# A change to a kernel

A Trainium2 kernel in raw Bass. Each change is traced through the code before it is run; then its result is given, and at the end why.

## The inputs

From the reference program:

~~~python
kernel_name = 'mk_xattn_ffn_d1_seqx_r2_7a18c0'
~~~

The reference program's inputs, by name, type and shape:

~~~text
x: float32 [16, 512, 512]
ctx_1024: float32 [16, 77, 512]
mask_Bx1xSxS2_ik0: int32 [16, 1, 512, 77]
L0_xattn_w_q: float32 [512, 512]
L0_xattn_b_q: float32 [512]
L0_xattn_w_k: float32 [512, 512]
L0_xattn_b_k: float32 [512]
L0_xattn_w_v: float32 [512, 512]
L0_xattn_b_v: float32 [512]
L0_xattn_w_out: float32 [512, 512]
L0_xattn_b_out: float32 [512]
L0_ffn_ln_gamma: float32 [512]
L0_ffn_ln_beta: float32 [512]
L0_ffn_fc1_q: int32 [512, 2048]
L0_ffn_fc1_scales: float32 [4, 2048]
L0_ffn_fc1_bias: float32 [2048]
L0_ffn_fc2_q: int32 [2048, 512]
L0_ffn_fc2_scales: float32 [16, 512]
L0_ffn_fc2_bias: float32 [512]
~~~

## The kernel

This version passes the check below. Parts that the changes do not touch are left out, as marked.

~~~python
from contextlib import ExitStack
import concourse.bass as bass
from concourse import mybir
F32 = mybir.dt.float32
F32R = mybir.dt.float32r
I32 = mybir.dt.int32
ALU = mybir.AluOpType
ACT = mybir.ActivationFunctionType
AX = mybir.AxisListType
P = 128
HI, LO = 0, 1
PASSES = ((HI, HI), (HI, LO), (LO, HI))
BATCH, SEQ, DM = 16, 512, 512
KEYS = 77
HEADS, DK = 16, 32
# ... lines 16 to 18 left out
SCALE = float(DK) ** -0.5
MASKED = -1.0e30
TT = SEQ // P
KT = DM // P
HG = P // DK
GK = HG * KEYS
NF = FF // P
CUTS = (0, 103, 206, GK)
CTX = BATCH * KEYS
CHUNK_B = 4
CHUNK = CHUNK_B * KEYS
LAST = BATCH - 1
def value_pieces():
    out = []
    for t in range(3):
        for j in range(HG):
            a, b = max(CUTS[t], j * KEYS), min(CUTS[t + 1], (j + 1) * KEYS)
            if a < b:
                out.append((t, a - CUTS[t], a - j * KEYS, b - a, j))
    return out
def wait(eng, sem, value):
    if isinstance(value, int) and value <= 0:
        return
    eng.wait_ge(sem, value)
# ... lines 43 to 46 left out
def keys_and_values(nc, outer, ctxT, wT, b_k, b_v, k_dram, v_dram, w_q, w_o, k_diag, v_diag):
# ... lines 48 to 50 left out
    with ExitStack() as ctx:
        def sb(name, shape, dt=F32):
            return ctx.enter_context(nc.sbuf_tensor(name, shape, dt))
        def sem(name):
            return ctx.enter_context(nc.semaphore(name))
        raw = [sb(f"w_raw{i}", [P, KT, DM]) for i in range(2)]
# ... lines 57 to 61 left out
        bv = sb("bv_row", [P, DM])
        k_out = [sb(f"k_out{i}", [P, 2, CHUNK], F32R) for i in range(2)]
        v32 = [sb(f"v32_{i}", [P, DM]) for i in range(2)]
# ... lines 65 to 70 stand in the diff
        w_hi, w_lo = sem("kv_w_hi"), sem("kv_w_lo")
        c_hi, c_lo = sem("ctx_hi"), sem("ctx_lo")
        full = sem("kv_full")
        k_hi, k_lo = sem("k_hi"), sem("k_lo")
        v_sum, v_hi, v_lo = sem("v_sum"), sem("v_hi"), sem("v_lo")
        k_kept = [sem(f"k_kept{i}") for i in range(2)]
        v_kept = [sem(f"v_kept{i}") for i in range(2)]
# ... lines 78 to 80 left out
        def _(sp):
            def load_w(i):
                sp.dma_start(raw[i % 2][:, :, :], wT[i].rearrange("(k p) n -> p k n", p=P)).then_inc(w_in[i], 16)
# ... lines 84 to 90 left out
            sp.dma_start(bv[:, :], b_v.partition_broadcast(P)).then_inc(bias_in, 16)
# ... lines 92 to 96 left out
            for i in range(2, 4):
                sp.wait_ge(w_lo, i - 1)
                load_w(i)
            for n in range(NK):
                c, g = n // KT, n % KT
                sp.wait_ge(k_lo, n + 1)
                for part in (HI, LO):
                    sp.dma_start(
                        k_dram[c * CHUNK_B:(c + 1) * CHUNK_B, :, part, g, :].rearrange("b p k -> p b k").bitcast(F32),
                        k_out[n % 2][:, part, :].rearrange("p (b k) -> p b k", k=KEYS).bitcast(F32),
# ... lines 107 to 117 left out
            nc.gpsimd.memset(k_diag[:, :, :, :].bitcast(F32), 0.0)
            nc.gpsimd.memset(v_diag[:, :, :, :, :].bitcast(F32), 0.0)
        @block.scalar
# ... lines 121 to 127 stand in the diff
                                     ACT.Copy).then_inc(c_hi, 1)
            hi_w(0)
            hi_ctx(0)
# ... lines 131 to 135 left out
            for n in range(NK):
# ... lines 137 to 140 left out
                nc.scalar.activation(k_out[n % 2][:, HI, :], bank[n % 4][:, 0:CHUNK], ACT.Identity,
                                     bias=bk[:, g:g + 1]).then_inc(k_hi, 1)
                if n in (4, 8):
                    hi_w(1 + n // 4)
            for r, (row, rows) in enumerate(ROWS):
                act.wait_ge(v_sum, r + 1)
                if r >= 2:
                    act.wait_ge(v_kept[r % 2], 16 * (r // 2))
                nc.scalar.activation(v_out[r % 2][0:rows, HI, :], v32[r % 2][0:rows, :], ACT.Copy).then_inc(v_hi, 1)
        @block.vector
# ... lines 151 to 158 stand in the diff
                nc.vector.tensor_tensor(ctx_s[:, LO, :, cols], ctx_raw[c % 2][:, :, :],
                                        ctx_s[:, HI, :, cols].bitcast(F32), ALU.subtract).then_inc(c_lo, 1)
            lo_w(0)
# ... lines 162 to 166 left out
            for n in range(NK):
                g = n % KT
                dve.wait_ge(k_hi, n + 1)
                nc.vector.scalar_tensor_tensor(
                    out=k_out[n % 2][:, LO, :], in0=bank[n % 4][:, 0:CHUNK], scalar=bk[:, g:g + 1],
                    in1=k_out[n % 2][:, HI, :].bitcast(F32), op0=ALU.add, op1=ALU.subtract).then_inc(k_lo, 1)
                if n in (4, 8):
                    lo_w(1 + n // 4)
            def lo_v(r):
                rows = ROWS[r][1]
                dve.wait_ge(v_hi, r + 1)
                nc.vector.tensor_tensor(v_out[r % 2][0:rows, LO, :], v32[r % 2][0:rows, :],
                                        v_out[r % 2][0:rows, HI, :].bitcast(F32), ALU.subtract).then_inc(v_lo, 1)
            for r, (row, rows) in enumerate(ROWS):
                dve.wait_ge(full, NK + r + 1)
                wait(dve, v_lo, r - 1)
# ... lines 183 to 188 left out
        def _(pe):
            for n in range(NK):
                c, g = n // KT, n % KT
                if n == 0:
                    pe.wait_ge(w_lo, 1)
# ... lines 194 to 203 left out
            pe.wait_ge(w_lo, 2)
            for r, (row, rows) in enumerate(ROWS):
# ... lines 206 to 209 left out
                for i, (s, m) in enumerate(PASSES):
                    for k in range(KT):
                        mm = nc.tensor.matmul(bank[(NK + r) % 4][0:rows, :], ctx_s[:, s, k, row:row + rows],
                                              w_v[:, m, k, :],
# ... lines 214 to 225 stand in the diff
PER_SEQ = 16
def ordinal(what, b):
    if isinstance(b, int):
# ... lines 229 to 233 left out
def attention(nc, x, mask, b_q, b_o, ident_dram, k_dram, v_dram, x2_dram, w_q, w_o, k_diag, v_diag):
    with ExitStack() as ctx:
        def sb(name, shape, dt=F32):
            return ctx.enter_context(nc.sbuf_tensor(name, shape, dt))
# ... lines 238 to 243 stand in the diff
        stats = sb("stats", [P, TT, 6])
        mv = sb("mv", [P, TT, 2])
        var_eps = sb("var_eps", [P, TT])
        neg_mean = sb("neg_mean", [P, TT])
        rstd = sb("rstd", [P, TT])
        shift = sb("shift", [P, TT])
        minus_half = sb("minus_half", [P, TT])
        carrier = sb("carrier", [P, 2])
# ... lines 252 to 258 stand in the diff
        aT = sb("aT", [P, 2, 2, KT, SEQ], F32R)
        res = sb("res", [P, TT, DM])
        mask_sb = sb("mask_sb", [P, 2, TT, KEYS], I32)
        bias = sb("bias", [P, 2, TT, KEYS])
# ... lines 263 to 265 left out
        const_in = sem("const_in")
        x_in = sem("x_in")
        mask_in, k_in, v_in = ([sem(f"{n}{i}") for i in range(2)] for n in ("mask_in", "k_in", "v_in"))
        res_in = [sem(f"res_in{t}") for t in range(TT)]
        x2_out = [sem(f"x2_out{t}") for t in range(TT)]
        half_set, ln_own, var_done, rstd_done, ln_done, xn_done = (
            sem(n) for n in ("half_set", "ln_own", "var_done", "rstd_done", "ln_done", "xn_done"))
        bias_done, res_ready = sem("bias_done"), sem("res_ready")
# ... lines 274 to 280 stand in the diff
            start()
            body(0, 0)
            body(1, 1)
# ... lines 284 to 289 left out
        def exists(b):
            return not isinstance(b, int) or 0 <= b < BATCH
        @block.sync
        def _(sp):
            def load_x(b):
                if exists(b):
                    if not (isinstance(b, int) and b == 0):
                        sp.wait_ge(work_full, ordinal("A3", b - 1) + 1)
                    sp.dma_start(x_sb[:, :, :], one(x, b).rearrange("o (t p) n -> (o p) t n", p=P)).then_inc(x_in, 16)
            def load_mask(b, par):
                if exists(b):
                    wait(sp, bias_done, b - 1)
                    sp.dma_start(mask_sb[:, par, :, :],
                                 one(mask, b).rearrange("o (t p) k -> (o p) t k", p=P)).then_inc(mask_in[par], 16)
            def load_k(b, par):
                if exists(b):
                    wait(sp, score_full, b * KT - KT)
                    for j in range(HG):
                        rows = slice(j * DK, (j + 1) * DK)
                        sp.dma_start(
                            k_diag[rows, par, :, j * KEYS:(j + 1) * KEYS].bitcast(F32),
                            one(k_dram, b)[:, rows, :, :, :].rearrange("o p t g k -> (o p) (t g) k").bitcast(F32),
                        ).then_inc(k_in[par], 16)
            def load_v(b, par):
                if exists(b):
                    if not (isinstance(b, int) and b < 2):
                        sp.wait_ge(work_full, ordinal("V3", b - 2) + 1)
                    seqs = v_dram.rearrange("(b k) (m d) -> b k m d", k=KEYS, d=P)
# ... lines 318 to 323 left out
            def load_res(b, t):
                if exists(b):
                    wait(sp, x2_out[t], b * 16)
                    sp.dma_start(res[:, t, :], one(x, b)[:, t * P:(t + 1) * P, :].rearrange("o p n -> (o p) n")
                                 ).then_inc(res_in[t], 16)
            def store_x2(b, t):
                if exists(b):
                    sp.wait_ge(work_free, ordinal(f"O{t}", b) + 1)
                    sp.dma_start(one(x2_dram, b)[:, t * P:(t + 1) * P, :].rearrange("o p n -> (o p) n"),
                                 res[:, t, :]).then_inc(x2_out[t], 16)
# ... lines 334 to 355 stand in the diff
                store_x2(LAST - 1, 3)
                for t in range(TT):
                    load_res(LAST, t)
# ... lines 359 to 364 left out
        def _(pool):
            def finish_ln(b):
                if exists(b):
                    pool.wait_ge(var_done, b * 2 + 2)
                    wait(pool, xn_done, b * TT)
                    nc.gpsimd.tensor_tensor(rstd[:, :], var_eps[:, :], minus_half[:, :], ALU.pow).then_inc(rstd_done, 1)
                    pool.wait_ge(rstd_done, b + 1)
                    nc.gpsimd.tensor_tensor(shift[:, :], neg_mean[:, :], rstd[:, :], ALU.mult).then_inc(ln_done, 1)
            def add_bo(b, t):
                if exists(b):
                    pool.wait_ge(res_in[t], b * 16 + 16)
                    nc.gpsimd.tensor_tensor(res[:, t, :], res[:, t, :], bo[:, :], ALU.add).then_inc(res_ready, 1)
            def norm(b, g):
                if exists(b):
                    pool.wait_ge(inverted, b * KT + (g + 1))
# ... lines 380 to 413 stand in the diff
                    add_bo(LAST, t)
# ... lines 415 to 424 stand in the diff
                if exists(b):
                    act.wait_ge(work_full, ordinal(f"A{k}", b) + 1)
                    if k == 0 and exists(b - 1):
                        act.wait_ge(work_full, ordinal("Q3", b - 1) + 1)
                    nc.scalar.activation(xT[:, HI, k, :], work[bank_of(f"A{k}", b)][:, :],
                                         ACT.Copy).then_inc(x_hi, 1)
            def q_his(b, g):
                if exists(b):
                    act.wait_ge(work_full, ordinal(f"Q{g}", b) + 1)
                    wait(act, score_full, b * KT + (g - 1))
                    nc.scalar.activation(qT[:, g % 2, HI, :], work[bank_of(f"Q{g}", b)][:, :], ACT.Identity,
                                         bias=bq[:, g:g + 1]).then_inc(q_hi, 1)
            def t_his(b, g, t):
                n = CUTS[t + 1] - CUTS[t]
                act.wait_ge(t_full, (b * KT + g) * 3 + (t + 1))
                if t == 0:
                    if g >= 2:
                        act.wait_ge(work_full, ordinal(f"V{g - 2}", b) + 1)
                    elif exists(b - 1):
# ... lines 444 to 453 stand in the diff
                    if g == 0 and exists(b - 2):
                        act.wait_ge(work_full, ordinal("O3", b - 2) + 1)
# ... lines 456 to 505 stand in the diff
                        nc.vector.bn_aggr(mv[:, t, :], stats[:, t, :]).then_inc(ln_own, 1)
                    dve.wait_ge(ln_own, b * 8 + 8)
                    nc.vector.tensor_scalar(var_eps[:, :], mv[:, :, 1], EPS, None, ALU.add).then_inc(var_done, 1)
                    nc.vector.tensor_scalar(neg_mean[:, :], mv[:, :, 0], -1.0, None, ALU.mult).then_inc(var_done, 1)
            def make_bias(b, par):
                if exists(b):
                    dve.wait_ge(mask_in[par], by_parity(b, par) * 8 + 16)
                    nc.vector.tensor_scalar(bias[:, par, :, :], mask_sb[:, par, :, :], 0.0, MASKED,
                                            ALU.is_equal, ALU.mult).then_inc(bias_done, 1)
            def x_los(b, k):
                if exists(b):
                    dve.wait_ge(x_hi, b * KT + (k + 1))
                    nc.vector.tensor_tensor(xT[:, LO, k, :], work[bank_of(f"A{k}", b)][:, :],
                                            xT[:, HI, k, :].bitcast(F32), ALU.subtract).then_inc(work_free, 1)
            def q_los(b, g):
                if exists(b):
                    dve.wait_ge(q_hi, b * KT + (g + 1))
                    nc.vector.scalar_tensor_tensor(
                        out=qT[:, g % 2, LO, :], in0=work[bank_of(f"Q{g}", b)][:, :], scalar=bq[:, g:g + 1],
                        in1=qT[:, g % 2, HI, :].bitcast(F32), op0=ALU.add, op1=ALU.subtract).then_inc(work_free, 1)
            def t_los(b, g, t):
                n = CUTS[t + 1] - CUTS[t]
                dve.wait_ge(t_hi, (b * KT + g) * 3 + (t + 1))
                nc.vector.tensor_tensor(pT[0:n, g % 2, LO, t, :], tbank[(g * 3 + t) % 2][0:n, :],
                                        pT[0:n, g % 2, HI, t, :].bitcast(F32), ALU.subtract).then_inc(t_lo, 1)
            def a_los(b, par, g):
                if exists(b):
                    dve.wait_ge(a_hi, b * KT + (g + 1))
                    nc.vector.tensor_tensor(aT[:, par, LO, g, :], work[bank_of(f"V{g}", b)][:, :],
                                            aT[:, par, HI, g, :].bitcast(F32), ALU.subtract).then_inc(work_free, 1)
            def mask_scores(b, par, g):
                if exists(b):
                    dve.wait_ge(score_full, b * KT + (g + 1))
# ... lines 539 to 542 left out
                    nc.vector.tensor_tensor(
                        prob[:, g, :, :].rearrange("p t (h k) -> p t h k", k=KEYS),
                        score[:, :, 0:GK].rearrange("p t (h k) -> p t h k", k=KEYS),
                        bias[:, par, :, :].unsqueeze(2).to_broadcast([P, TT, HG, KEYS]),
                        ALU.add).then_inc(masked, 1)
            def by_head(g):
                return prob[:, g, :, :].rearrange("p t (h k) -> p (t h) k", k=KEYS)
# ... lines 550 to 556 stand in the diff
                    nc.vector.tensor_reduce(total[:, g, :], by_head(g), AX.X, ALU.add).then_inc(totalled, 1)
                    dve.wait_ge(totalled, b * KT + (g + 1))
                    nc.vector.reciprocal(inv[:, g, :], total[:, g, :]).then_inc(inverted, 1)
            def project(b, t):
                if exists(b):
                    dve.wait_ge(work_full, ordinal(f"O{t}", b) + 1)
                    dve.wait_ge(res_ready, b * TT + (t + 1))
                    nc.vector.tensor_tensor(res[:, t, :], work[bank_of(f"O{t}", b)][:, :], res[:, t, :],
# ... lines 565 to 622 stand in the diff
                for t in range(TT):
                    project(LAST, t)
            run(dve, start, body, end)
        @block.tensor
        def _(pe):
            def free_bank(what, b):
                wait(pe, work_free, ordinal(what, b) - 1)
                return work[bank_of(what, b)]
            def transpose_x(b, k):
                if exists(b):
                    if k == 0:
                        pe.wait_ge(xn_done, b * TT + TT)
                    to = free_bank(f"A{k}", b)
                    for t in range(TT):
                        mm = nc.tensor.transpose(to[:, t * P:(t + 1) * P], x_sb[:, t, k * P:(k + 1) * P],
                                                 ident[:, :])
                    mm.then_inc(work_full, 1)
            def queries(b, g):
                if exists(b):
                    to = free_bank(f"Q{g}", b)
                    if g == 0:
                        pe.wait_ge(work_free, ordinal("A3", b) + 1)
                    for i, (s, m) in enumerate(PASSES):
                        for k in range(KT):
                            mm = nc.tensor.matmul(to[:, :], w_q[:, s, k, g * P:(g + 1) * P], xT[:, m, k, :],
                                                  start=(i == 0 and k == 0), stop=(i == 2 and k == KT - 1))
                    mm.then_inc(work_full, 1)
            def scores(b, par, g):
                if exists(b):
                    pe.wait_ge(work_free, ordinal(f"Q{g}", b) + 1)
                    if g == 0:
                        pe.wait_ge(k_in[par], by_parity(b, par) * (8 * HG) + 16 * HG)
                    wait(pe, masked, b * KT + g)
# ... lines 656 to 659 left out
                    mm.then_inc(score_full, 1)
            def transpose_p(b, g, t):
                n = (b * KT + g) * 3 + t
                if t == 0:
                    pe.wait_ge(normed, b * KT + (g + 1))
                wait(pe, t_lo, n - 1)
                for tt in range(TT):
                    mm = nc.tensor.transpose(tbank[(g * 3 + t) % 2][0:CUTS[t + 1] - CUTS[t], tt * P:(tt + 1) * P],
                                             prob[:, g, tt, CUTS[t]:CUTS[t + 1]], ident[:, :])
                mm.then_inc(t_full, 1)
            def weigh_values(b, par, g):
# ... lines 671 to 682 left out
            def project(b, par, t):
                if exists(b):
                    to = free_bank(f"O{t}", b)
                    if t == 0:
                        pe.wait_ge(work_free, ordinal("V3", b) + 1)
                    for i, (s, m) in enumerate(PASSES):
                        for g in range(KT):
                            mm = nc.tensor.matmul(to[:, :], aT[:, par, s, g, t * P:(t + 1) * P], w_o[:, m, g, :],
                                                  start=(i == 0 and g == 0), stop=(i == 2 and g == KT - 1))
                    mm.then_inc(work_full, 1)
            def start():
                pe.wait_ge(const_in, 48)
                for k in range(KT):
                    transpose_x(0, k)
                queries(0, 0)
                queries(0, 1)
# ... lines 699 to 731 stand in the diff
                for t in range(TT):
                    project(LAST, 1, t)
            run(pe, start, body, end)
def feed_forward(nc, x2_dram, out, ident_dram, gamma, beta, q1, s1, b1, q2, s2, b2):
    with ExitStack() as ctx:
        def sb(name, shape, dt=F32):
            return ctx.enter_context(nc.sbuf_tensor(name, shape, dt))
        def sem(name):
            return ctx.enter_context(nc.semaphore(name))
# ... lines 741 to 758 left out
        stats, mv = sb("stats3", [P, TT, 6]), sb("mv3", [P, TT, 2])
# ... lines 760 to 770 left out
        const_in, b2_done = sem("const_in3"), sem("b2_done")
        w_in = [sem(f"w_in3_{i}") for i in range(2)]
        w_f, w1_hi, w1_lo, w2_hi, w2_lo = (sem(n) for n in ("w_f", "w1_hi", "w1_lo", "w2_hi", "w2_lo"))
        b1_full, b1_sum, b1_done = sem("b1_full"), sem("b1_sum"), sem("b1_done")
        x2_in = [sem(f"x2_in{i}") for i in range(2)]
        out_kept = [sem(f"out_kept{i}") for i in range(2)]
        half_set, own, var_done, rstd_done, ln_done = (
            sem(n) for n in ("half_set3", "ln_own3", "var_done3", "rstd_done3", "ln_done3"))
        h_done, r_done, res_done = sem("h_done"), sem("r_done"), sem("res_done")
        h_full, h_hi, h_lo = sem("h_full"), sem("h_hi"), sem("h_lo")
        f_full, th_done, y_done, a_done, a_hi, a_lo = (
            sem(n) for n in ("f_full", "th_done", "y_done", "a_done", "a_hi3", "a_lo3"))
        g_done, acc_full, out_ready = sem("g_done"), sem("acc_full"), sem("out_ready")
# ... lines 784 to 796 left out
        def exists(b):
            return not isinstance(b, int) or 0 <= b < BATCH
# ... lines 799 to 801 left out
        def _(sp):
# ... lines 803 to 814 left out
            def load_w(f):
# ... lines 816 to 823 left out
                sp.dma_start(w1_f[i][:, :].rearrange("p (k n) -> p k n", n=P),
                             s1[:, cols].partition_broadcast(P)).then_inc(w_in[i], 16)
                sp.dma_start(q2_sb[i][:, :], q2[cols, :]).then_inc(w_in[i], 16)
                sp.dma_start(w2_f[i][:, :], s2[f, :].partition_broadcast(P)).then_inc(w_in[i], 16)
            def start():
                load_x2(0, 0)
                load_w(0)
                for to, of in ((ident, ident_dram), (gam, gamma), (bet, beta), (b1_in, b1)):
                    sp.dma_start(to[:, :], of).then_inc(const_in, 16)
                load_w(1)
                sp.dma_start(b2_half[:, :], b2.partition_broadcast(P)).then_inc(const_in, 16)
# ... lines 835 to 847 left out
        def _(pool):
# ... lines 849 to 854 left out
            def finish_ln(b):
                if exists(b):
                    pool.wait_ge(var_done, b * 3 + 3)
                    wait(pool, r_done, b * TT)
                    nc.gpsimd.tensor_tensor(rstds[:, :, :], var_eps[:, :, :], minus_half[:, :, :],
                                            ALU.pow).then_inc(rstd_done, 1)
                    pool.wait_ge(rstd_done, b + 1)
                    nc.gpsimd.tensor_tensor(h_shift[:, :], neg_mean[:, :], h_scale, ALU.mult).then_inc(ln_done, 1)
                    nc.gpsimd.tensor_tensor(u_shift[:, :], neg_mean[:, :], rstds[:, 0, :], ALU.mult).then_inc(ln_done, 1)
                    nc.gpsimd.tensor_scalar(u_scale[:, :], rstds[:, 0, :], 1.0, None, ALU.add).then_inc(ln_done, 1)
            def start():
                nc.gpsimd.memset(minus_half[:, :, :], -0.5).then_inc(half_set, 1)
                pool.wait_ge(half_set, 1)
                finish_ln(0)
                pool.wait_ge(b2_done, 1)
                residual(0, 0)
            def body(b, par):
                finish_ln(b + 1)
# ... lines 873 to 875 left out
        def _(act):
            def make_h(b, par):
                if exists(b):
                    act.wait_ge(ln_done, b * 3 + 3)
                    if exists(b - 1):
                        act.wait_ge(h_full, b * KT)
                    for t in range(TT):
                        nc.scalar.activation(h[:, t, :], x2[:, par, t, :], ACT.Identity,
                                             scale=rstds[:, 1, t:t + 1], bias=h_shift[:, t:t + 1]).then_inc(h_done, 1)
            def make_r(b, par):
                if exists(b):
                    for t in range(TT):
                        act.wait_ge(h_done, b * TT + (t + 1))
                        nc.scalar.activation(x2[:, par, t, :], x2[:, par, t, :], ACT.Identity,
                                             scale=u_scale[:, t:t + 1], bias=u_shift[:, t:t + 1]).then_inc(r_done, 1)
            def h_his(b, par, k):
                if exists(b):
# ... lines 893 to 899 left out
                    nc.scalar.activation(hT[par][:, HI, k, :], h_bank[k % 2][:, :], ACT.Copy).then_inc(h_hi, 1)
            def split_w(f):
                act.wait_ge(w_f, 2 * f + 2)
                for k in range(KT):
                    nc.scalar.activation(w1[:, HI, k, f * P:(f + 1) * P], w1_f[f % 2][:, k * P:(k + 1) * P],
                                         ACT.Copy, scale=gam[:, k:k + 1]).then_inc(w1_hi, 1)
                nc.scalar.activation(w2[:, HI, f, :], w2_f[f % 2][:, :], ACT.Copy, scale=0.25).then_inc(w2_hi, 1)
            def silu(b, f):
# ... lines 908 to 912 left out
                wait(act, a_lo, n - 1)
                nc.scalar.activation(th[:, i, :], f_bank[i][:, :], ACT.Tanh, scale=0.5,
                                     bias=b1_half[:, f:f + 1]).then_inc(th_done, 1)
                nc.scalar.activation(y[:, i, :], f_bank[i][:, :], ACT.Identity,
                                     bias=b1_all[:, f:f + 1]).then_inc(y_done, 1)
            def a_his(b, f):
                n = b * NF + f
                act.wait_ge(a_done, n + 1)
                wait(act, g_done, n - 1)
                nc.scalar.activation(a[:, f % 2, HI, :], y[:, f % 2, :], ACT.Copy).then_inc(a_hi, 1)
# ... lines 923 to 947 left out
        def _(dve):
# ... lines 949 to 975 left out
            def split_w(f):
                i = f % 2
                dve.wait_ge(w1_hi, KT * (f + 1))
                for k in range(KT):
                    ins = nc.vector.scalar_tensor_tensor(
# ... lines 981 to 1167 left out
~~~

## The check

Each version is built for the chip and then run in the instruction-level simulator with its race detector on. The run must end, and the outputs must be finite and agree with the reference within bounds. A version can fail by a data race, a semaphore race, a deadlock, NaN or inf, wrong values, a read of memory that it has not written, or a refusal by the build. The simulator fills memory that was never written with NaN and refuses most reads of bytes that still belong to an earlier tile.

## Change 1, to the kernel above

~~~diff
--- before.py
+++ after.py
@@ -65,6 +65,7 @@
         v_out = [sb(f"v_out{i}", [P, 2, DM], F32R) for i in range(2)]
         bank = [ctx.enter_context(nc.psum_tensor(f"kv_bank{i}", [P, 512], F32)) for i in range(4)]
         split_to = [w_k, w_v, w_q, w_o]
+        factor = [1.0, 1.0, SCALE, 1.0]
         w_in = [sem(f"w_in{i}") for i in range(4)]
         c_in = [sem(f"ctx_in{i}") for i in range(NC)]
         bias_in = sem("kv_bias_in")
@@ -121,7 +122,8 @@
         def _(act):
             def hi_w(i):
                 act.wait_ge(w_in[i], 16)
-                nc.scalar.activation(split_to[i][:, HI, :, :], raw[i % 2][:, :, :], ACT.Copy).then_inc(w_hi, 1)
+                nc.scalar.activation(split_to[i][:, HI, :, :], raw[i % 2][:, :, :], ACT.Copy,
+                                     scale=factor[i]).then_inc(w_hi, 1)
             def hi_ctx(c):
                 act.wait_ge(c_in[c], 16)
                 nc.scalar.activation(ctx_s[:, HI, :, c * CHUNK:(c + 1) * CHUNK], ctx_raw[c % 2][:, :, :],
@@ -151,8 +153,9 @@
         def _(dve):
             def lo_w(i):
                 dve.wait_ge(w_hi, i + 1)
-                nc.vector.tensor_tensor(split_to[i][:, LO, :, :], raw[i % 2][:, :, :],
-                                        split_to[i][:, HI, :, :].bitcast(F32), ALU.subtract).then_inc(w_lo, 1)
+                nc.vector.scalar_tensor_tensor(
+                    out=split_to[i][:, LO, :, :], in0=raw[i % 2][:, :, :], scalar=factor[i],
+                    in1=split_to[i][:, HI, :, :].bitcast(F32), op0=ALU.mult, op1=ALU.subtract).then_inc(w_lo, 1)
             def lo_ctx(c):
                 dve.wait_ge(c_hi, c + 1)
                 cols = slice(c * CHUNK, (c + 1) * CHUNK)
@@ -214,12 +217,12 @@
                                               start=(i == 0 and k == 0), stop=(i == 2 and k == KT - 1))
                 mm.then_inc(full, 1)
 def attention_order():
-    order = [(f"A{i}", 0) for i in range(KT)] + [("Q0", 0), ("Q1", 0), ("Q2", 0)]
+    order = [(f"A{i}", 0) for i in range(KT)] + [(f"Q{g}", 0) for g in range(KT)] + [(f"A{i}", 1) for i in range(KT)]
     for b in range(BATCH):
-        order += [("Q3", b), ("O3", b - 2), ("V3", b - 1)]
-        order += [(f"A{i}", b + 1) for i in range(KT)] + [("V0", b), ("Q0", b + 1), ("O0", b - 1)]
-        order += [("Q1", b + 1), ("O1", b - 1), ("V1", b)]
-        order += [("Q2", b + 1), ("O2", b - 1), ("V2", b)]
+        order += [("Q0", b + 1), ("O3", b - 2), ("V3", b - 1)]
+        order += [("Q1", b + 1), ("O0", b - 1), ("V0", b)]
+        order += [("Q2", b + 1), ("O1", b - 1), ("V1", b)]
+        order += [("Q3", b + 1), ("A0", b + 2), ("O2", b - 1), ("A1", b + 2), ("V2", b), ("A2", b + 2), ("A3", b + 2)]
     order += [("O3", LAST - 1), ("V3", LAST)] + [(f"O{i}", LAST) for i in range(TT)]
     return {x: n for n, x in enumerate(x for x in order if 0 <= x[1] < BATCH)}
 ORDER = attention_order()
@@ -238,6 +241,7 @@
         def sem(name):
             return ctx.enter_context(nc.semaphore(name))
         ident = sb("ident", [P, P])
+        bq_in = sb("bq_in", [P, KT])
         bq = sb("bq_col", [P, KT])
         bo = sb("bo_row", [P, DM])
         x_sb = sb("x_sb", [P, TT, DM])
@@ -252,7 +256,7 @@
         xT = sb("xT", [P, 2, KT, SEQ], F32R)
         qT = sb("qT", [P, 2, 2, SEQ], F32R)
         prob = sb("prob", [P, KT, TT, GK])
-        peak = sb("peak", [P, KT, TT * HG])
+        neg_peak = sb("neg_peak", [P, KT, TT * HG])
         total = sb("total", [P, KT, TT * HG])
         inv = sb("inv", [P, KT, TT * HG])
         pT = sb("pT", [P, 2, 2, 3, SEQ], F32R)
@@ -274,7 +278,7 @@
         work_full, work_free = sem("work_full"), sem("work_free")
         t_full, t_hi, t_lo = sem("t_full"), sem("t_hi"), sem("t_lo")
         x_hi, q_hi, a_hi = sem("x_hi"), sem("q_hi"), sem("a_hi")
-        score_full, masked, peaked, shifted = (sem(n) for n in ("score_full", "masked", "peaked", "shifted"))
+        score_full, masked, peaked, bq_done = (sem(n) for n in ("score_full", "masked", "peaked", "bq_done"))
         exp_done, totalled, inverted, normed = (sem(n) for n in ("exp_done", "totalled", "inverted", "normed"))
         block = ctx.enter_context(nc.Block())
         def run(eng, start, body, end):
@@ -334,22 +338,24 @@
             def start():
                 load_x(0)
                 sp.dma_start(ident[:, :], ident_dram).then_inc(const_in, 16)
-                sp.dma_start(bq[:, :], b_q).then_inc(const_in, 16)
+                sp.dma_start(bq_in[:, :], b_q).then_inc(const_in, 16)
+                sp.dma_start(bo[:, :], b_o.partition_broadcast(P)).then_inc(const_in, 16)
                 load_mask(0, 0)
                 load_k(0, 0)
+                load_x(1)
+                load_k(1, 1)
+                load_mask(1, 1)
                 load_v(0, 0)
-                sp.dma_start(bo[:, :], b_o.partition_broadcast(P)).then_inc(const_in, 16)
-                load_x(1)
             def body(b, par):
-                load_mask(b + 1, 1 - par)
                 load_res(b - 1, 0)
+                load_x(b + 2)
                 load_res(b - 1, 1)
-                load_k(b + 1, 1 - par)
+                load_res(b - 1, 2)
+                load_k(b + 2, par)
                 store_x2(b - 2, 3)
                 load_v(b + 1, 1 - par)
-                load_x(b + 2)
-                load_res(b - 1, 2)
                 load_res(b - 1, 3)
+                load_mask(b + 2, par)
                 for t in range(3):
                     store_x2(b - 1, t)
             def end():
@@ -380,34 +386,22 @@
                     p = prob[:, g, :, :].rearrange("p t (h k) -> p (t h) k", k=KEYS)
                     nc.gpsimd.tensor_tensor(p, p, inv[:, g, :].unsqueeze(2).to_broadcast([P, TT * HG, KEYS]),
                                             ALU.mult).then_inc(normed, 1)
-            def shift_scores(b, g):
-                if exists(b):
-                    pool.wait_ge(peaked, b * KT + (g + 1))
-                    p = prob[:, g, :, :].rearrange("p t (h k) -> p (t h) k", k=KEYS)
-                    nc.gpsimd.tensor_tensor(p, p, peak[:, g, :].unsqueeze(2).to_broadcast([P, TT * HG, KEYS]),
-                                            ALU.subtract).then_inc(shifted, 1)
             def start():
                 nc.gpsimd.memset(minus_half[:, :], -0.5).then_inc(half_set, 1)
                 pool.wait_ge(half_set, 1)
                 finish_ln(0)
+                finish_ln(1)
+                norm(0, 0)
                 pool.wait_ge(const_in, 48)
-                shift_scores(0, 0)
-                shift_scores(0, 1)
-                norm(0, 0)
-                finish_ln(1)
             def body(b, par):
                 norm(b, 1)
-                shift_scores(b, 2)
                 add_bo(b - 1, 0)
                 norm(b, 2)
-                shift_scores(b, 3)
                 add_bo(b - 1, 1)
                 norm(b, 3)
-                shift_scores(b + 1, 0)
+                finish_ln(b + 2)
                 add_bo(b - 1, 2)
                 norm(b + 1, 0)
-                shift_scores(b + 1, 1)
-                finish_ln(b + 2)
                 add_bo(b - 1, 3)
             def end():
                 for t in range(TT):
@@ -415,10 +409,10 @@
             run(pool, start, body, end)
         @block.scalar
         def _(act):
-            def make_xn(b):
+            def make_xn(b, tiles):
                 if exists(b):
                     act.wait_ge(ln_done, b + 1)
-                    for t in range(TT):
+                    for t in tiles:
                         nc.scalar.activation(x_sb[:, t, :], x_sb[:, t, :], ACT.Identity,
                                              scale=rstd[:, t:t + 1], bias=shift[:, t:t + 1]).then_inc(xn_done, 1)
             def x_his(b, k):
@@ -444,10 +438,16 @@
                         act.wait_ge(work_full, ordinal(f"V{g + 2}", b - 1) + 1)
                 nc.scalar.activation(pT[0:n, g % 2, HI, t, :], tbank[(g * 3 + t) % 2][0:n, :],
                                      ACT.Copy).then_inc(t_hi, 1)
-            def exps(b, g):
-                if exists(b):
-                    act.wait_ge(shifted, b * KT + (g + 1))
-                    nc.scalar.activation(prob[:, g, :, :], prob[:, g, :, :], ACT.Exp, scale=SCALE).then_inc(exp_done, 1)
+            def exps(b, g, t):
+                if exists(b):
+                    if t == 0:
+                        act.wait_ge(peaked, b * KT + (g + 1))
+                    for j in range(HG):
+                        tile = prob[:, g, t, j * KEYS:(j + 1) * KEYS]
+                        ins = nc.scalar.activation(tile, tile, ACT.Exp, scale=1.0,
+                                                   bias=neg_peak[:, g, t * HG + j:t * HG + j + 1])
+                    if t == TT - 1:
+                        ins.then_inc(exp_done, 1)
             def a_his(b, par, g):
                 if exists(b):
                     act.wait_ge(work_full, ordinal(f"V{g}", b) + 1)
@@ -456,50 +456,56 @@
                     nc.scalar.activation(aT[:, par, HI, g, :], work[bank_of(f"V{g}", b)][:, :],
                                          ACT.Copy).then_inc(a_hi, 1)
             def start():
-                act.wait_ge(const_in, 48)
-                make_xn(0)
+                make_xn(0, range(TT))
                 for k in range(KT):
                     x_his(0, k)
-                q_his(0, 0)
-                q_his(0, 1)
-                q_his(0, 2)
-                exps(0, 0)
-                exps(0, 1)
-                make_xn(1)
+                act.wait_ge(bq_done, 1)
+                for g in range(KT):
+                    q_his(0, g)
+                make_xn(1, range(TT))
+                for t in range(TT):
+                    exps(0, 0, t)
+                for k in range(KT):
+                    x_his(1, k)
+                for t in range(TT):
+                    exps(0, 1, t)
             def body(b, par):
-                for t in range(3):
-                    t_his(b, 0, t)
-                q_his(b, 3)
-                a_his(b - 1, 1 - par, 3)
-                exps(b, 2)
-                t_his(b, 1, 0)
-                x_his(b + 1, 0)
-                t_his(b, 1, 1)
-                x_his(b + 1, 1)
-                x_his(b + 1, 2)
-                t_his(b, 1, 2)
-                x_his(b + 1, 3)
-                a_his(b, par, 0)
-                q_his(b + 1, 0)
-                exps(b, 3)
-                for g in (2, 3):
-                    for t in range(3):
-                        t_his(b, g, t)
-                    q_his(b + 1, g - 1)
-                    a_his(b, par, g - 1)
-                    exps(b + 1, g - 2)
-                make_xn(b + 2)
+                for g in range(KT):
+                    eb, eg = (b, g + 2) if g < 2 else (b + 1, g - 2)
+                    t_his(b, g, 0)
+                    t_his(b, g, 1)
+                    exps(eb, eg, 0)
+                    exps(eb, eg, 1)
+                    t_his(b, g, 2)
+                    exps(eb, eg, 2)
+                    exps(eb, eg, 3)
+                    q_his(b + 1, g)
+                    if g == 2:
+                        make_xn(b + 2, (0, 1, 2, 3))
+                    if g == 3:
+                        x_his(b + 2, 0)
+                        x_his(b + 2, 1)
+                    if g == 0:
+                        a_his(b - 1, 1 - par, 3)
+                    else:
+                        a_his(b, par, g - 1)
+                    if g == 3:
+                        x_his(b + 2, 2)
+                        x_his(b + 2, 3)
             def end():
                 a_his(LAST, 1, 3)
             run(act, start, body, end)
         @block.vector
         def _(dve):
+            def token_stats(b, tiles):
+                if exists(b):
+                    if tiles[0] == 0:
+                        dve.wait_ge(x_in, b * 16 + 16)
+                        wait(dve, ln_done, b)
+                    for t in tiles:
+                        nc.vector.bn_stats(stats[:, t, :], x_sb[:, t, :]).then_inc(ln_own, 1)
             def layernorm(b):
                 if exists(b):
-                    dve.wait_ge(x_in, b * 16 + 16)
-                    wait(dve, ln_done, b)
-                    for t in range(TT):
-                        nc.vector.bn_stats(stats[:, t, :], x_sb[:, t, :]).then_inc(ln_own, 1)
                     dve.wait_ge(ln_own, b * 8 + 4)
                     nc.vector.tensor_copy(carrier[:, 1:2], carrier[:, 0:1])
                     for t in range(TT):
@@ -550,7 +556,8 @@
             def peaks(b, g):
                 if exists(b):
                     dve.wait_ge(masked, b * KT + (g + 1))
-                    nc.vector.tensor_reduce(peak[:, g, :], by_head(g), AX.X, ALU.max).then_inc(peaked, 1)
+                    nc.vector.tensor_reduce(neg_peak[:, g, :], by_head(g), AX.X, ALU.max,
+                                            negate=True).then_inc(peaked, 1)
             def totals(b, g):
                 if exists(b):
                     dve.wait_ge(exp_done, b * KT + (g + 1))
@@ -565,58 +572,66 @@
                                             ALU.add).then_inc(work_free, 1)
             def start():
                 nc.vector.memset(carrier[:, 0:1], 0.0)
+                token_stats(0, range(TT))
+                layernorm(0)
                 dve.wait_ge(const_in, 48)
-                layernorm(0)
+                nc.vector.tensor_scalar(bq[:, :], bq_in[:, :], SCALE, None, ALU.mult).then_inc(bq_done, 1)
                 make_bias(0, 0)
                 for k in range(KT):
                     x_los(0, k)
+                dve.wait_ge(bq_done, 1)
                 q_los(0, 0)
                 q_los(0, 1)
                 mask_scores(0, 0, 0)
+                q_los(0, 2)
                 peaks(0, 0)
-                q_los(0, 2)
                 mask_scores(0, 0, 1)
+                q_los(0, 3)
+                token_stats(1, range(TT))
+                layernorm(1)
                 peaks(0, 1)
-                layernorm(1)
+                mask_scores(0, 0, 2)
+                peaks(0, 2)
+                for k in range(KT):
+                    x_los(1, k)
                 totals(0, 0)
+                totals(0, 1)
             def body(b, par):
-                t_los(b, 0, 0)
-                t_los(b, 0, 1)
-                totals(b, 1)
-                mask_scores(b, par, 2)
-                t_los(b, 0, 2)
-                peaks(b, 2)
-                q_los(b, 3)
-                project(b - 2, 3)
-                a_los(b - 1, 1 - par, 3)
-                t_los(b, 1, 0)
-                x_los(b + 1, 0)
-                t_los(b, 1, 1)
-                x_los(b + 1, 1)
-                totals(b, 2)
-                mask_scores(b, par, 3)
-                x_los(b + 1, 2)
-                t_los(b, 1, 2)
-                x_los(b + 1, 3)
-                peaks(b, 3)
-                a_los(b, par, 0)
-                q_los(b + 1, 0)
-                project(b - 1, 0)
-                make_bias(b + 1, 1 - par)
-                for g in (2, 3):
+                for g in range(KT):
                     t_los(b, g, 0)
                     t_los(b, g, 1)
-                    if g == 2:
-                        totals(b, 3)
+                    if g == 0:
+                        mask_scores(b, par, 3)
                     else:
-                        totals(b + 1, 0)
-                    mask_scores(b + 1, 1 - par, g - 2)
+                        mask_scores(b + 1, 1 - par, g - 1)
                     t_los(b, g, 2)
-                    peaks(b + 1, g - 2)
-                    q_los(b + 1, g - 1)
-                    project(b - 1, g - 1)
-                    a_los(b, par, g - 1)
-                layernorm(b + 2)
+                    if g == 0:
+                        peaks(b, 3)
+                    else:
+                        peaks(b + 1, g - 1)
+                    q_los(b + 1, g)
+                    if g < 2:
+                        totals(b, g + 2)
+                    else:
+                        totals(b + 1, g - 2)
+                    if g == 0:
+                        project(b - 2, 3)
+                        make_bias(b + 1, 1 - par)
+                        token_stats(b + 2, (0, 1))
+                        a_los(b - 1, 1 - par, 3)
+                    else:
+                        if g == 3:
+                            x_los(b + 2, 0)
+                        project(b - 1, g - 1)
+                        if g == 1:
+                            token_stats(b + 2, (2, 3))
+                            layernorm(b + 2)
+                        if g == 3:
+                            x_los(b + 2, 1)
+                        a_los(b, par, g - 1)
+                    if g == 3:
+                        x_los(b + 2, 2)
+                        x_los(b + 2, 3)
             def end():
                 project(LAST - 1, 3)
                 a_los(LAST, 1, 3)
@@ -699,33 +714,33 @@
                 scores(0, 0, 0)
                 queries(0, 2)
                 scores(0, 0, 1)
+                queries(0, 3)
+                scores(0, 0, 2)
+                for k in range(KT):
+                    transpose_x(1, k)
             def body(b, par):
-                transpose_p(b, 0, 0)
-                transpose_p(b, 0, 1)
-                scores(b, par, 2)
-                transpose_p(b, 0, 2)
-                queries(b, 3)
-                project(b - 2, par, 3)
-                weigh_values(b - 1, 1 - par, 3)
-                transpose_p(b, 1, 0)
-                transpose_x(b + 1, 0)
-                transpose_p(b, 1, 1)
-                transpose_x(b + 1, 1)
-                scores(b, par, 3)
-                transpose_x(b + 1, 2)
-                transpose_p(b, 1, 2)
-                transpose_x(b + 1, 3)
-                weigh_values(b, par, 0)
-                queries(b + 1, 0)
-                project(b - 1, 1 - par, 0)
-                for g in (2, 3):
+                for g in range(KT):
                     transpose_p(b, g, 0)
                     transpose_p(b, g, 1)
-                    scores(b + 1, 1 - par, g - 2)
+                    if g == 0:
+                        scores(b, par, 3)
+                    else:
+                        scores(b + 1, 1 - par, g - 1)
                     transpose_p(b, g, 2)
-                    queries(b + 1, g - 1)
-                    project(b - 1, 1 - par, g - 1)
-                    weigh_values(b, par, g - 1)
+                    queries(b + 1, g)
+                    if g == 0:
+                        project(b - 2, par, 3)
+                        weigh_values(b - 1, 1 - par, 3)
+                    else:
+                        if g == 3:
+                            transpose_x(b + 2, 0)
+                        project(b - 1, 1 - par, g - 1)
+                        if g == 3:
+                            transpose_x(b + 2, 1)
+                        weigh_values(b, par, g - 1)
+                    if g == 3:
+                        transpose_x(b + 2, 2)
+                        transpose_x(b + 2, 3)
             def end():
                 project(LAST - 1, 0, 3)
                 weigh_values(LAST, 1, 3)
~~~

### Trace

**Step 1. The hunks in order.**
- `factor`, `hi_w`, `lo_w`: SCALE is folded into `w_q` in both halves.
- `attention_order`: new sequence for `work` banks and ordinals.
- `bq_in` is added; `peak` becomes `neg_peak`; `shifted` becomes `bq_done`.
- SP: `bo` and the loads for sequence 1 move into start; `load_k` and `load_mask` now run for b+2.
- Pool: `shift_scores` goes; `finish_ln(b + 2)` moves.
- ACT: `exps` becomes 16 activations per group with a bias; body reordered.
- DVE: `token_stats` is split from `layernorm`; `bq` is scaled; `negate=True`; body reordered.
- PE: body reordered, A(b+2) transposed one body earlier.

**Step 2. Scaling.** HI = round(raw·SCALE); LO = `op0=ALU.mult, op1=ALU.subtract`, so raw·SCALE − HI. `factor[2]` matches `split_to[2] = w_q`. The bias is scaled by `bq = bq_in * SCALE`. Scores thus arrive scaled, and `exps` uses `scale=1.0`. A fully masked row gives −1e30 + 1e30 = 0, as before. `ACT.Copy` with a scale is already used at `scale=0.25`; the immediate is fp32 on both engines. The values agree.

**Step 3. Who writes `bq` before its readers?** DVE waits `const_in` 48 (ident, bq_in, bo: exactly three DMAs), writes `bq` and increments `bq_done`. `act.wait_ge(bq_done, 1)` precedes `q_his(0, 0)`; DVE waits it before `q_los(0, 0)`. ACT lost its `const_in` wait but touches none of those inputs otherwise. Pool keeps its wait for `bo`, PE its wait for `ident`.

**Step 4. Does PE issue follow ORDER?** Start: A0–A3(0) are 0–3, Q0–Q3(0) are 4–7, A0–A3(1) are 8–11. Body: Q0(b+1), O3(b−2), V3(b−1); Q1, O0(b−1), V0; Q2, O1, V1; Q3, A0(b+2), O2, A1, V2, A2, A3. That is 16, equal to `PER_SEQ`, and PE's branches produce it exactly. DVE frees in the same order: `q_los`, `project`, `a_los`, and for g=3 q3, x0, project 2, x1, a2, x2, x3. The end matches: O3(14), V3(15), O0..O3(15). `free_bank` at ordinal n waits n−1 frees, which leaves two alternating banks safe.

Symbolic ordinals: body 0 holds 11 and body 1 holds 15, so Q0(2) to Q0(3) is 15 while later distances are 16. Symbolic b cannot begin before 2, and then Q is at least 3 and A at least 4, all in the periodic part. The reference index inside `ordinal` lies in omitted lines, as does the loop range in `run`; the earlier body already used b+2 in `load_x` and `finish_ln`.

**Step 5. Start, for deadlock.** PE: Q0, Q1, scores 0, Q2, scores 1, Q3, scores 2, A(1). `scores(0,0,1)` waits masked 1; DVE does `mask_scores` 0 before `q_los` 2. `q_his(0,3)` waits score_full 2, and scores 1 is ahead of Q3. `scores(0,0,2)` waits masked 2, which DVE reaches before `q_los` 3. `layernorm(1)` needs `load_x(1)`, which waits work_full 4. Pool's `finish_ln(1)` precedes `norm(0,0)`, and DVE runs `layernorm(1)` before `totals(0,0)`. ACT's `make_xn(1)` then allows A(1); A2(1), ordinal 10, waits 9 frees, given by `x_los(1,0)`. No cycle.

**Step 6. Middle trip, b=4.** g=0: scores(4,3), masked count 19 already met; peaks(4,3); exps(4,2) uses a peak from body 3; totals(4,2) lets Pool do norm(4,2). g=1: scores(5,0) waits Q0(5) freed in g=0 and K loaded in body 3; exps(4,3), totals(4,3), project(3,0), then `layernorm(6)`. Pool: norm(4,3), then `finish_ln(6)`. g=2: exps(5,0) precedes `make_xn(6)`, so totals(5,0) does not hang on it. g=3: A(6) waits xn_done 28. `add_bo(3,0)` and `(3,1)` need SP's early loads; `load_x(6)` between them waits A3(5), from body 3. Closed.

**Step 7. SP, b=4.** `load_k(6,0)` waits score_full 20, meaning scores(4,3), the last reader of `k_diag[0]`. `load_res(3,3)` waits x2_out[3] at 48; `store_x2(2,3)` stands earlier in the same body. `load_mask(6,0)` waits bias_done 5: `make_bias(4)` has read that slot. None of these waits on work that needs a later SP entry of the body. Body 15 drops every b+1 and b+2 load through `exists`, and end loads res 15 after `store_x2(14,3)`.

**Step 8. `neg_peak` and `prob` reuse.** Could peaks(b+1,0) overwrite a bias still being read by exps(b,0)? DVE earlier ran totals(b,0), which waits `exp_done`. Only the sixteenth activation increments it; the Trainium skill's PSUM page makes ScalarE's queue strict FIFO, so the earlier fifteen precede it. Index `t * HG + j` agrees with `by_head`'s (t h), and the [P,1] SBUF operand is a legal bias.

Could mask_scores(b+1,0), now in g=1, overwrite `prob` slot 0 under a transpose? DVE has already issued `t_los(b,0,2)`, whose `t_hi` follows `t_full` of the third transpose. `inv` slots close on the same chain, because PE waited `normed`. The waits in the omitted part of `mask_scores` are not needed for this.

**Step 9. Layernorm and xT.** `token_stats` waits x_in and ln_done only for tile 0; tiles 2, 3 follow on the same queue. Its `ln_done >= b` covers Pool's reads of `var_eps` and `neg_mean`, and `stats` was read before that. `ln_own` still counts 8 per sequence. `finish_ln(b)` waits `xn_done` b·4 before rewriting `rstd`. `load_x(b+2)` waits A3(b+1). `x_his(b+2,0)` waits Q3(b+1), the last reader of `xT`, and DVE's LO write follows x_hi.

**Step 10. qT, pT, aT.** `q_his(b+1,0)` waits score_full 4b+3, so scores(b,2) is done with slot 0; g=1 waits scores(b,3). `t_his(b,1,0)` waits V3(b−1), issued in g=0; `t_his(b,2,0)` waits V0(b), in g=1. `a_his(b,0)` waits O3(b−2), in g=0. PSUM banks are handed over by the same counts: `scores` waits all previous `masked`, `transpose_p` waits t_lo n−1.

**Step 11. Weighing.** No fault was found. The riskiest new access is the bias read of `neg_peak` by sixteen activations under one increment, closed by `ins.then_inc(exp_done, 1)` and the wait in `totals`. What stays open is the omitted reference of `ordinal`. Every printed line supports correct values and a finished run, so a pass is expected.

Verdict before the run: it passes the check (chance of passing: 84 in 100).

### Result

The version passed the check.

## Why change 1 passed

A near version deadlocked:

~~~text
DeadlockException: Deadlock detected!
simulate(): machine quiescent with 15 timeline(s) still parked — deadlock:
  Core 0: SP waits for PE, PE waits for SP.
  The program has branches, so an instruction said to be still to come may never run.
  Core 0: SP is stuck at I-703 (DMACopy, kernel.py:302): work_full (Sem147) is 0 and must be >= 4. PE I-3120 (Matmult, kernel.py:652) would add 1, but come
~~~

From that version to this one:

~~~diff
--- before.py
+++ after.py
@@ -340,4 +340,5 @@
                 sp.dma_start(ident[:, :], ident_dram).then_inc(const_in, 16)
                 sp.dma_start(bq_in[:, :], b_q).then_inc(const_in, 16)
+                sp.dma_start(bo[:, :], b_o.partition_broadcast(P)).then_inc(const_in, 16)
                 load_mask(0, 0)
                 load_k(0, 0)
@@ -346,5 +347,4 @@
                 load_mask(1, 1)
                 load_v(0, 0)
-                sp.dma_start(bo[:, :], b_o.partition_broadcast(P)).then_inc(const_in, 16)
             def body(b, par):
                 load_res(b - 1, 0)
~~~

It holds because SP issues all three increments of `const_in` before its first wait on PE. In `start`, `load_x(0)` skips its wait; then come `ident`, `bq_in` and the line that decides it, `sp.dma_start(bo[:, :], b_o.partition_broadcast(P)).then_inc(const_in, 16)`, giving 48. Only later comes `load_x(1)`, which waits `ordinal("A3", 0) + 1` = 4 on `work_full`. PE's `pe.wait_ge(const_in, 48)` is met, so A0 to A3 raise `work_full` to 4.

The near version issues the `bo` load after `load_v(0, 0)`, hence behind `load_x(1)`. `const_in` stops at 32, PE never begins its first transpose, and `work_full` stays 0. The message gives that half: SP I-703 finds `work_full` 0 and needs 4, and "SP waits for PE, PE waits for SP". Its text is cut before PE's wait, which is likely the one on `const_in`.

The kernel before the change was protected by issuing the `bo` load ahead of `load_x(1)`, although behind `load_v(0, 0)`. The rule comes from the code and the message: a wait blocks every later issue on its engine, here the DMA that another engine needs. On a chip the near version should hang as well (not run).

The trace in hindsight. Step 3 counted "exactly three DMAs" and step 5 noted that `load_x(1)` "waits work_full 4", but step 5's "No cycle" never placed the `bo` load against `load_x(1)` on SP. That order is the deciding fact, so the real risk was only half closed. Step 1 is false in "`bo` and the loads for sequence 1 move into start": the `bo` load and `load_x(1)` already stood in `start`, and only `load_k(1, 1)` and `load_mask(1, 1)` are new there, so what changes for `bo` is its place among the loads.

Step 4 is false in "Q is at least 3 and A at least 4": with b = 2, `scores(b, par, 3)` uses Q3(2), and `load_x(b + 2)` and `queries(b + 1, 0)` use A3(3). Both lie in body 1's tail, after its one missing entry O3(-1), so their distance to the next is still 16.

The other counts, 11, 15, 9, 19, 28, 20 and 48, hold. The result settles the doubt over the unseen reference in `ordinal`.

To carry over. When start-up loads are reordered around one that waits on another engine, check that every DMA counted by that engine's first wait is issued on the queue before the blocking load, not merely that the count adds up.
